# A change to a kernel

A Trainium2 kernel in Tile for eight cores. Each change is traced through the code before it is run; then its result is given, and at the end why.

## The inputs

From the reference program:

~~~python
kernel_name = 'mk_hybrid_d1_jaxref_r4_00306e'
~~~

The reference program's inputs, by name, type and shape, before any split over the cores:

~~~text
L0_attn_a_x: bfloat16 [1, 4096, 256]
L0_attn_a_Wq: bfloat16 [256, 256]
L0_attn_a_Wk: bfloat16 [256, 256]
L0_attn_a_Wv: bfloat16 [256, 256]
L0_attn_a_Wo: bfloat16 [256, 256]
L0_attn_a_bo: bfloat16 [256]
L0_attn_a_denom_bias: bfloat16 [1, 16, 1, 1]
L0_attn_b_q_proj_weight: bfloat16 [256, 256]
L0_attn_b_k_proj_weight: bfloat16 [256, 256]
L0_attn_b_v_proj_weight: bfloat16 [256, 256]
L0_attn_b_o_proj_weight: bfloat16 [256, 256]
L0_ffn_phi_w: bfloat16 [2048, 256]
L0_ffn_phi_b: bfloat16 [2048]
L0_ffn_expert_w: bfloat16 [64, 256, 256]
L0_ffn_expert_b: bfloat16 [64, 256]
~~~

## The kernel

This version passes the check below.

~~~python
from contextlib import ExitStack
import concourse.bass as bass
from concourse import mybir
BF = mybir.dt.bfloat16
F32 = mybir.dt.float32
ACTF = mybir.ActivationFunctionType
ALU = mybir.AluOpType
AX = mybir.AxisListType
ET = mybir.EngineType
G8 = [list(range(8))]
FULL = 0.97
def input_shard_spec():
    m = ("core_a", "core_b", "hbm")
    return {
        "L0_attn_a_denom_bias": (None, m, None, None),
        "L0_ffn_expert_w": (m, None, None),
        "L0_ffn_expert_b": (m, None),
    }
def kernel(tc, ins, outs):
    nc = tc.nc
    V, S, G, PE, SP = nc.vector, nc.scalar, nc.gpsimd, nc.tensor, nc.sync
    out = outs[0]
    PSUM = bass.MemoryType.PSUM
    st = ExitStack()
    const = st.enter_context(tc.tile_pool(name="const", bufs=1))
    work = st.enter_context(tc.tile_pool(name="work", bufs=2))
    psO = st.enter_context(tc.tile_pool(name="psO", bufs=1, space=PSUM))
    pools = {}
    def banks(name, bufs, side=False):
        if "pool" in pools:
            pools.pop("stack").close()
        pools["stack"] = ExitStack()
        pools["side"] = side
        pools["pool"] = pools["stack"].enter_context(tc.tile_pool(name=name, bufs=bufs, space=PSUM))
    turns = [0]
    def mt(shape, dtype, name):
        turns[0] ^= 1
        if turns[0] and pools.get("side"):
            return pools["pool"].tile(shape, dtype, name=name, tag="side")
        return psO.tile(shape, dtype, name=name, tag="misc")
    def bank(shape, dtype=F32):
        return pools["pool"].tile(shape, dtype, name="bank")
    def warm(n, after=None):
        ps = psO.tile([128, 512], F32, name="ops")
        if after is not None:
            PE.matmul(ps[:, 0:128], lhsT=after, rhs=after, start=True, stop=True, skip_group_check=True)
        for _ in range(n):
            PE.matmul(ps[:], lhsT=nomask[:, 0:128], rhs=nomask[:], start=True, stop=True, skip_group_check=True)
    def exchange(dst, src, repeat=None, rearrange=None):
        with tc.collective(replica_groups=G8, shared_outs=[dst], sems=1) as cc:
            (recv,) = cc.sems
            inc = cc.remote_dma_broadcast_einops(
                dst, src, remote_sem=recv, repeat=repeat, rearrange=rearrange
            )
            cc.wait_inc(recv, inc, acquire=[dst])
    pid = SP.partition_id()
    x_sb = [const.tile([128, 256], F32, name="x_sb%d" % t) for t in range(4)]
    x_ld = [const.tile([128, 256], BF, name="x_ld%d" % t) for t in range(4)]
    xv = ins["L0_attn_a_x"][0].rearrange("(t r p) d -> t r p d", r=8, p=128)
    for t in range(4):
        SP.dma_start(out=x_ld[t][:], in_=xv[t, bass.ds(pid, 1)].rearrange("o p d -> (o p) d"))
    wn = {}
    wns = const.tile([128, 8, 2, 256], BF, name="wns", tag="wn")
    for key, nm, eng in (
        ("qA", "L0_attn_a_Wq", S), ("kA", "L0_attn_a_Wk", S), ("vA", "L0_attn_a_Wv", S),
        ("oA", "L0_attn_a_Wo", SP),
        ("qB", "L0_attn_b_q_proj_weight", None), ("kB", "L0_attn_b_k_proj_weight", None),
        ("vB", "L0_attn_b_v_proj_weight", None), ("oB", "L0_attn_b_o_proj_weight", None),
    ):
        t_ = wns[:, len(wn)]
        wn[key] = t_
        if eng is not None:
            eng.dma_start(out=t_, in_=ins[nm][:, :].rearrange("(o p) i -> p o i", p=128))
    phn = const.tile([128, 16, 256], BF, name="phn", tag="XTX")
    phb = const.tile([128, 2048], BF, name="phb")
    G.memset(phb[:], 0.0)
    ew = const.tile([128, 8, 2, 256], BF, name="ew")
    eb = const.tile([128, 2, 256], BF, name="eb")
    def late_loads():
        S.dma_start(out=phn[:], in_=ins["L0_ffn_phi_w"][:, :].rearrange("(o p) i -> p o i", p=128))
        S.dma_start(out=phb[0:1, :], in_=ins["L0_ffn_phi_b"][:].partition_broadcast(1))
        yield 2
        for key, nm in (("qB", "L0_attn_b_q_proj_weight"), ("kB", "L0_attn_b_k_proj_weight"),
                        ("vB", "L0_attn_b_v_proj_weight"), ("oB", "L0_attn_b_o_proj_weight")):
            SP.dma_start(out=wn[key], in_=ins[nm][:, :].rearrange("(o p) i -> p o i", p=128))
        SP.dma_start(out=ew[:], in_=ins["L0_ffn_expert_w"][:, :, :].rearrange("n (k p) h -> p n k h", p=128))
        for n in range(8):
            SP.dma_start(out=eb[32 * (n % 4):32 * (n % 4) + 32, n // 4, :],
                         in_=ins["L0_ffn_expert_b"][n].partition_broadcast(32))
        for t in range(4):
            yield 1
            add_bias(t)
    def add_bias(t):
        G.tensor_tensor(out=x_sb[t][:], in0=x_ld[t][:], in1=bo[:], op=ALU.add)
    bo = const.tile([128, 256], BF, name="bo")
    SP.dma_start(out=bo[:], in_=ins["L0_attn_a_bo"][:].partition_broadcast(128))
    db_ld = const.tile([128, 2], BF, name="db_ld")
    SP.dma_start(out=db_ld[:], in_=ins["L0_attn_a_denom_bias"][0, :, 0, 0].partition_broadcast(128))
    edb = const.tile([128, 2], F32, name="edb")
    def diag_fill(ap, pattern, base):
        G.affine_select(out=ap, in_=ap, pattern=pattern, compare_op=ALU.not_equal, fill=1.0,
                        base=base, channel_multiplier=1)
    ident = const.tile([128, 128], BF, name="ident")
    V.memset(ident[:], 0.0)
    diag_fill(ident[:], [[-1, 128]], 0)
    ones = const.tile([128, 128], BF, name="ones")
    V.memset(ones[:], 1.0)
    mhalf = const.tile([128, 4], F32, name="mhalf")
    V.memset(mhalf[:], -0.5)
    tri = const.tile([128, 4, 128], BF, name="tri")
    V.memset(tri[:], 0.0)
    G.affine_select(out=tri[:], in_=tri[:], pattern=[[0, 4], [1, 128]], compare_op=ALU.is_ge, fill=-1e30,
                    base=0, channel_multiplier=-1)
    nomask = const.tile([128, 512], BF, name="nomask")
    V.memset(nomask[:], 0.0)
    QA = [const.tile([128, 8, 128], BF, name="QA%d" % t) for t in range(2)] * 2
    KA = [const.tile([128, 8, 128], BF, name="KA%d" % t) for t in range(2)] * 2
    VA = [const.tile([128, 8, 2, 32], BF, name="VA%d" % t) for t in range(4)]
    U32 = mybir.dt.uint32
    for t in range(4):
        if t < 2:
            V.memset(QA[t][:].bitcast(U32), 0)
            V.memset(KA[t][:].bitcast(U32), 0)
            for u in range(4):
                V.memset(KA[t][:, :, 32 * u + 16:32 * u + 18], 1.0)
        V.memset(VA[t][:].bitcast(U32), 0)
        G.memset(VA[t][:, :, :, 16:17], 1.0)
    fold = const.tile([128, 64], BF, name="fold")
    G.memset(fold[:], 0.0)
    diag_fill(fold[:], [[-1, 64]], 0)
    diag_fill(fold[:], [[-1, 64]], -64)
    QT = [const.tile([128, 8, 128], BF, name="QT%d" % t) for t in range(4)]
    KT = [const.tile([128, 8, 128], BF, name="KT%d" % t) for t in range(4)]
    S.activation(out=edb[:], in_=db_ld[:], func=ACTF.Exp)
    WT = {a: const.tile([128, 2, 8, 3, 32], BF, name="WT" + a) for a in "AB"}
    WoT = {a: const.tile([32, 8, 256], BF, name="WoT" + a) for a in "AB"}
    phT = const.tile([128, 2, 2048], BF, name="phT")
    def prep_qkv(a):
        for qi, q in enumerate("qkv"):
            w = wn[q + a]
            ps = bank([128, 2, 256], BF) if a == "A" else mt([128, 2, 256], BF, name="wps")
            for i in range(2):
                for o in range(2):
                    PE.transpose(ps[:, i, o * 128:(o + 1) * 128], w[:, o, i * 128:(i + 1) * 128], ident[:])
            src = ps[:].rearrange("p i (s c) -> p i s c", c=32)
            if a == "A":
                S.copy(out=WT[a][:, :, :, qi, :], in_=src)
            else:
                V.tensor_copy(out=WT[a][:, :, :, qi, :], in_=src)
            yield 1
    def prep_o(a):
        w = wn["o" + a]
        for rr in range(2):
            ps = mt([32, 4, 256], BF, name="wps2")
            for r in range(4):
                for o in range(2):
                    PE.transpose(ps[:, r, o * 128:(o + 1) * 128],
                                 w[:, o, (rr * 4 + r) * 32:(rr * 4 + r) * 32 + 32], ident[:])
            V.tensor_copy(out=WoT[a][:, rr * 4:rr * 4 + 4, :], in_=ps[:])
            yield 1
    def prep_phi():
        for i in range(2):
            for h in range(2):
                ps = mt([128, 1024], BF, name="wps3")
                for o in range(8):
                    PE.transpose(ps[:, o * 128:(o + 1) * 128], phn[:, h * 8 + o, i * 128:(i + 1) * 128], ident[:])
                V.tensor_copy(out=phT[:, i, h * 1024:(h + 1) * 1024], in_=ps[:])
                yield 1
    def ln_stats(xin):
        stats = work.tile([128, 6], F32, name="stats")
        mv = work.tile([128, 2], F32, name="mv")
        rstd = work.tile([128, 1], F32, name="rstd")
        V.bn_stats(out=stats[:], in_=xin)
        V.bn_aggr(out=mv[:], in_=stats[:])
        V.tensor_scalar(out=rstd[:], in0=mv[:, 1:2], scalar1=1e-5, scalar2=None, op0=ALU.add)
        G.tensor_tensor(out=rstd[:], in0=rstd[:], in1=mhalf[:, 0:1], op=ALU.pow)
        return mv, rstd
    def ln_norm(t, xin, st_):
        mv, rstd = st_
        xn = work.tile([128, 256], BF, name="xn%d" % t, bufs=1)
        V.tensor_scalar(out=xn[:], in0=xin, scalar1=mv[:, 0:1], scalar2=rstd[:],
                        op0=ALU.subtract, op1=ALU.mult)
        return xn
    def ln_turn(t, xn, ps, eng=None):
        for i in range(2):
            PE.transpose(ps[:, i], xn[:, i * 128:(i + 1) * 128], ident[:])
        xT = work.tile([128, 2, 128], BF, name="xT%d" % t, bufs=1)
        if eng is S:
            S.copy(out=xT[:], in_=ps[:])
        else:
            V.tensor_copy(out=xT[:], in_=ps[:])
        return xT
    RXt = [const.tile([128, 8, 96], BF, name="RX%d" % t) for t in range(2)]
    RX23 = const.tile([128, 8, 2, 96], BF, name="RX23")
    RX = [RXt[0][:], RXt[1][:], RX23[:, :, 0], RX23[:, :, 1]]
    def front_sum(a, t):
        if a == "A":
            return None
        ps = bank([128, 256])
        combine_mm(t, ps[:])
        return ps
    def front_stats(a, t, ps):
        xin = x_ld[t][:]
        if a == "B":
            V.tensor_tensor(out=x_sb[t][:], in0=x_sb[t][:], in1=ps[:], op=ALU.add)
            xin = x_sb[t][:]
        return xin, ln_stats(xin)
    def front_norm(a, t, ps):
        return ln_norm(t, *front_stats(a, t, ps))
    def qkv(a, xT, hf, ps, TXt, eng):
        for i in range(2):
            PE.matmul(ps[:], lhsT=xT[:, i], rhs=WT[a][:, i, 4 * hf:4 * hf + 4].rearrange("p s q c -> p (s q c)"),
                      start=(i == 0), stop=(i == 1))
        dst = TXt[:, 4 * hf:4 * hf + 4, :]
        if eng is S:
            S.copy(out=dst, in_=ps[:].rearrange("p (s c) -> p s c", c=96))
        else:
            V.tensor_copy(out=dst, in_=ps[:].rearrange("p (s c) -> p s c", c=96))
    def front_qkv(a, t, xn, TXt):
        xT = ln_turn(t, xn, bank([128, 2, 128], BF), S)
        if a == "A":
            warm(2)
        for hf in range(2):
            qkv(a, xT, hf, bank([128, 384]), TXt, S)
    def front_rest(a, xs, TX):
        for i in range(2):
            xT = ln_turn(2 + i, xs[i], mt([128, 2, 128], BF, name="xtp"))
            yield 1
            for hf in range(2):
                qkv(a, xT, hf, mt([128, 384], F32, name="qkvps"), TX[:, :, i], V)
                yield 1
        exchange(RX23[:].rearrange("p r t f -> p r (t f)"), TX[:].rearrange("p r t f -> p r (t f)"),
                 rearrange="R p S f -> S p R f")
        yield 4
    def turn(src, dst, t, eng=None):
        ps = bank([128, 8, 128], BF) if t == 0 else mt([128, 8, 128], BF, name="btp")
        for u in range(8):
            PE.transpose(ps[:, u], src[t][:, u], ident[:])
        if eng is S:
            S.copy(out=dst[t][:], in_=ps[:])
        else:
            V.tensor_copy(out=dst[t][:], in_=ps[:])
    def row_max(t, QAv):
        neg = work.tile([128, 128], F32, name="neg", tag="xt", bufs=1)
        V.memset(neg[:], 0.0)
        G.affine_select(out=neg[:], in_=neg[:], pattern=[[-1, 128]], compare_op=ALU.is_ge, fill=-1e30,
                        base=0, channel_multiplier=1)
        for T in range(8):
            for h in range(2):
                rows = slice(32 * h, 32 * h + 16)
                nk = 8 * t + T + 1
                mxs = work.tile([128, 9], F32, name="mxs")
                n = 0
                for k0 in range(0, nk, 4):
                    w = min(4, nk - k0)
                    ps = mt([128, 512], F32, name="rmp")
                    PE.matmul(ps[:, 0:w * 128], lhsT=QT[t][rows, T],
                              rhs=KT[k0 // 8][rows, k0 % 8:k0 % 8 + w].rearrange("p t c -> p (t c)"),
                              start=True, stop=True)
                    if k0 + w == nk:
                        d = slice((w - 1) * 128, w * 128)
                        V.tensor_tensor(out=ps[:, d], in0=ps[:, d], in1=neg[:], op=ALU.add)
                    V.tensor_reduce(out=mxs[:, n:n + 1], in_=ps[:, 0:w * 128], axis=AX.X, op=ALU.max)
                    n += 1
                m = work.tile([128, 1], F32, name="mrow")
                hi = work.tile([128, 2], BF, name="mhi")
                V.tensor_reduce(out=m[:], in_=mxs[:, 0:n], axis=AX.X, op=ALU.max)
                V.tensor_scalar(out=hi[:, 0:1], in0=m[:], scalar1=-1.0, scalar2=None, op0=ALU.mult)
                V.scalar_tensor_tensor(out=hi[:, 1:2], in0=m[:], scalar=-1.0, in1=hi[:, 0:1],
                                       op0=ALU.mult, op1=ALU.subtract)
                for u in range(2):
                    V.tensor_copy(out=QAv[:, T, u, h, 16:18], in_=hi[:])
    def build(a, t):
        QAv = QA[t][:].rearrange("p T (u h c) -> p T u h c", u=2, h=2)
        KAv = KA[t][:].rearrange("p T (u h c) -> p T u h c", u=2, h=2)
        Rq = RX[t][:, :, 0:32].rearrange("p T (h c) -> p T h c", c=16)
        Rk = RX[t][:, :, 32:64].rearrange("p T (h c) -> p T h c", c=16)
        Rv = RX[t][:, :, 64:96].rearrange("p T (h c) -> p T h c", c=16)
        while pending(("build", t - 1)) or t > 1 and pending("front"):
            yield 1
        for u in range(2):
            (V if t == 0 else G).tensor_copy(out=KAv[:, :, u, :, 0:16], in_=Rk)
        for u in range(2):
            if t == 0:
                S.copy(out=QAv[:, :, u, :, 0:16], in_=Rq)
            else:
                G.tensor_copy(out=QAv[:, :, u, :, 0:16], in_=Rq)
        G.tensor_copy(out=VA[t][:, :, :, 0:16], in_=Rv)
        if a == "B" and not slow:
            own = work.tile([128, 8, 2, 16], F32, name="own", tag="thb", bufs=1)
            V.tensor_tensor(out=own[:], in0=Rq, in1=Rk, op=ALU.mult)
            owns = work.tile([128, 8, 2], F32, name="owns", bufs=1)
            V.tensor_reduce(out=owns[:], in_=own[:], axis=AX.X, op=ALU.add)
            for u in range(2):
                V.tensor_scalar(out=QAv[:, :, u, :, 16], in0=owns[:], scalar1=-1.0, scalar2=-240.0,
                                op0=ALU.mult, op1=ALU.add)
        yield 2
        turn(KA, KT, t)
        yield 1
        turn(QA, QT, t, S if t == 0 else None)
        if slow:
            row_max(t, QAv)
            turn(QA, QT, t)
        yield 1
    OS = {}
    CHK = const.tile([128, 960], F32, name="CHK")
    DEN = CHK[:, 0:128].rearrange("p (a j k) -> p a j k", a=2, j=8)
    TOT = CHK[:, 128:192].rearrange("p (j k) -> p j k", j=8)
    SD = CHK[:, 192:704].rearrange("p (a t n) -> p a t n", a=2, t=4)
    SC = CHK[:, 704:960].rearrange("p (a t n) -> p a t n", a=2, t=4)
    slow = False
    queue, other = [], []
    named = {}
    deferred = []
    def flush(due=1 << 30):
        while deferred and deferred[0][0] <= due:
            deferred.pop(0)[1]()
    clock = [0]
    def push(gen, name=None, front=False, to=None):
        ent = [gen, clock[0]]
        to = queue if to is None else to
        if front:
            to.insert(0, ent)
        else:
            to.append(ent)
        if name is not None:
            named[name] = ent
    def drain(name):
        ent = named.pop(name, None)
        for q in (queue, other):
            if ent in q:
                flush()
                for _ in ent[0]:
                    flush()
                q.remove(ent)
    def pending(name):
        return named.get(name) in queue or named.get(name) in other
    balance = [0]
    cols = [0]
    class Counted:
        def matmul(self, out, lhsT, rhs, **kw):
            cols[0] += rhs.free_size() * rhs.partition_size() // 128
            return nc.tensor.matmul(out, lhsT=lhsT, rhs=rhs, **kw)
        def transpose(self, out, in_, idn):
            cols[0] += in_.free_size()
            return nc.tensor.transpose(out, in_, idn)
    PE = Counted()
    def tick(n):
        clock[0] += 1
        tick_steps(n)
    def tick_steps(n):
        before = cols[0]
        flush(clock[0])
        step(queue, True)
        step(other, False)
    def step(q, one):
        before = cols[0]
        for ent in list(q):
            if ent in q and ent[1] <= clock[0]:
                try:
                    ent[1] = clock[0] + (next(ent[0]) or 1)
                except StopIteration:
                    if ent in q:
                        q.remove(ent)
                if one and cols[0] > before:
                    break
    def attention(a):
        ai = "AB".index(a)
        caps = (3, 2) if a == "A" else (3, 3)
        flat = []
        for j in range(8):
            flat.append(("D1", j, 0, None))
            flat.append(("D2", j, 1, None))
            units = [(u % 2, u // 2) for u in range(8 * j)]
            first = 2 if a == "A" else 3
            m = -(-(8 * j + 3 - first) // sum(caps)) if j else 0
            sizes = list(caps) * m
            sizes[0:1] = [first] * len(sizes[0:1])
            if a == "B":
                sizes = [3] * (8 * j // 3) + [8 * j % 3] * (8 * j % 3 > 0)
            spare = sum(sizes) - 8 * j
            for p in range(len(sizes) - 1, 0, -1):
                if spare and sizes[p] == 3:
                    sizes[p] -= 1
                    spare -= 1
            assert sum(sizes) == 8 * j
            b = 0
            for n in sizes:
                grp = sorted(units[b:b + n])
                b += n
                flat.append(("off", j, int(b == n and a == "A"), grp))
            if a == "A" and not sizes:
                flat.append(("off", j, 1, []))
            if sizes or a == "A":
                flat[-1] = ("last",) + flat[-1][1:]
        bufs, b = [], 0
        for gr in flat:
            if gr[0] == "D1" and a == "A":
                b = 0
            bufs.append(b)
            b ^= 1
        def q_ap(g, j, lo, hi=4):
            r0 = 4 * (j % 2)
            return QT[j // 2][32 * g:32 * g + 32, r0 + lo:r0 + hi].rearrange("p t c -> p (t c)")
        def k_ap(g, kt):
            return KT[kt // 8][32 * g:32 * g + 32, kt % 8]
        def pieces(kind):
            if kind == "D1":
                return ([(h, d, 512 * h + 128 * d, 128, d, d + 1) for d in range(4) for h in range(2)]
                        + [(0, 1, 1024, 256, 2, 4)])
            return ([(h, d, 512 * h + off, w, lo, 4) for d, off, w, lo in ((0, 0, 384, 1), (2, 384, 128, 3))
                     for h in range(2)] + [(1, 1, 1024, 256, 2, 4)] * (a == "B"))
        def columns(gr):
            kind, j, gi, units = gr
            if kind in ("D1", "D2"):
                return 1280 if kind == "D1" or a == "B" else 1024
            return 1024 + 256 if gi else 512 * len(units)
        def do_qk(gr, i):
            kind, j, gi, units = gr
            b = bufs[i]
            ps = pools["pool"].tile([128, 512 * caps[b]], F32, name="sps%d" % b)
            if kind in ("off", "last"):
                for i, (h, kt) in enumerate(units):
                    g = (2 * kt + h) % 4
                    PE.matmul(ps[:, i * 512:(i + 1) * 512], lhsT=k_ap(g, kt), rhs=q_ap(g, j, 0),
                              start=True, stop=True, skip_group_check=True)
                if gi:
                    PE.matmul(ps[:, 1024:1280], lhsT=k_ap(3, 4 * j + 1), rhs=q_ap(3, j, 2), start=True, stop=True,
                              skip_group_check=True)
                return ps
            for h, d, off, w, lo, hi in pieces(kind):
                g = h + 2 * (w == 256)
                PE.matmul(ps[:, off:off + w], lhsT=k_ap(g, 4 * j + d), rhs=q_ap(g, j, lo, hi),
                          start=(off == 1024 or d == 0), stop=(kind == "D2" or w == 256), skip_group_check=True)
            if kind == "D1":
                for hh in range(2):
                    PE.matmul(ps[:, 512 * hh:512 * hh + 512], lhsT=ident[:],
                              rhs=tri[:].rearrange("p d c -> p (d c)"), start=False, stop=True, skip_group_check=True)
            return ps
        def vmax(o, i0, i1):
            V.tensor_tensor(out=o, in0=i0, in1=i1, op=ALU.max)
        def do_exp(gr, ps):
            kind, j, gi, units = gr
            n = columns(gr)
            pt = work.tile([128, 1536], BF, name="pt", bufs=5)
            lo = 0 if units is None or units else 1024
            S.activation(out=pt[:, lo:n], in_=ps[:, lo:n], func=ACTF.Exp, scale=0.25)
            return pt
        M, held = {}, {}
        def do_max(gr, pt):
            kind, j, gi, units = gr
            if kind == "D1":
                held["acc"] = work.tile([128, 2048], BF, name="acc")
                held["D1"] = pt
                held["live"] = set()
                M[j] = held["acc"][:, 512:1536].rearrange("p (h q) -> p h q", h=2)
                return
            m, acc, live = M[j], held["acc"], held["live"]
            if kind == "D2":
                d1 = held.pop("D1")
                t1 = d1[:, 0:1024].rearrange("p (h q) -> p h q", h=2)
                d2 = pt[:, 0:1024].rearrange("p (h q) -> p h q", h=2)
                vmax(m[:, :, 128:512], t1[:, :, 128:512], d2[:, :, 0:384])
                V.tensor_copy(out=m[:, :, 0:128], in_=t1[:, :, 0:128])
                vmax(m[:, 0, 256:512], m[:, 0, 256:512], d1[:, 1024:1280])
                vmax(m[:, :, 384:512], m[:, :, 384:512], d2[:, :, 384:512])
                return
            if gi:
                vmax(m[:, 1, 256:512], m[:, 1, 256:512], pt[:, 1024:1280])
            hs = [h for h, _ in units]
            if not hs:
                return
            lo = 512 if hs[0:2] == [0, 1] else 0
            n = 512 * len(hs)
            x = {0: 0, 1: 1536}.get(hs[1] if len(hs) == 3 else None)
            if x is not None and x not in live:
                live.add(x)
                vmax(acc[:, 512:1536], acc[:, 512:1536], pt[:, 512 - lo:1536 - lo])
                V.tensor_copy(out=acc[:, x:x + 512], in_=pt[:, x - lo:x - lo + 512])
            else:
                vmax(acc[:, lo:lo + n], acc[:, lo:lo + n], pt[:, 0:n])
            if kind == "last":
                for x in sorted(live):
                    h = x // 1536
                    vmax(m[:, h], m[:, h], acc[:, x:x + 512])
        def do_pv(gr, pt, ops, started):
            kind, j, gi, units = gr
            if kind in ("off", "last"):
                lst = [((2 * kt + h) % 4, h, kt, i * 512, 512, 0, 4) for i, (h, kt) in enumerate(units)]
                if gi:
                    lst.append((1 + 2 * (j > 0), 1, 4 * j + 1, 1024, 256, 2, 4))
            else:
                lst = [(h + 2 * (j > 0 and w != 128), h, 4 * j + d, off, w, lo, hi) for h, d, off, w, lo, hi in pieces(kind)]
            for g, h, kt, off, w, lo, hi in lst:
                PE.matmul(ops[32 * g:32 * g + 32, 128 * lo:128 * hi], lhsT=VA[kt // 8][:, kt % 8, h],
                          rhs=pt[:, off:off + w], start=g not in started, stop=True,
                          skip_group_check=True)
                started.add(g)
        def finish(j, osb):
            rows = 64 if j == 0 else 128
            yield 1
            fps = mt([128, 4, 2, 32], F32, name="fps")
            for t in range(4):
                PE.matmul(fps[:, t], lhsT=osb[0:rows, t * 128:(t + 1) * 128], rhs=fold[0:rows], start=True, stop=True)
            on = work.tile([128, 4, 2, 32], F32, name="on")
            V.tensor_copy(out=on[:], in_=fps[:])
            den = DEN[:, ai, j].rearrange("p (t h) -> p t h", h=2)
            G.tensor_copy(out=den, in_=on[:, :, :, 16])
            rden = work.tile([128, 4, 2], F32, name="rden")
            if a == "A":
                yield 2
                mps = mt([128, 2, 4, 128], BF, name="mps")
                for h in range(2):
                    for t in range(4):
                        PE.transpose(mps[:, h, t], M[j][:, h, t * 128:(t + 1) * 128], ident[:])
                pm = work.tile([128, 2, 4], F32, name="pm")
                V.tensor_reduce(out=pm[:], in_=mps[:], axis=AX.X, op=ALU.max)
                tot = TOT[:, j].rearrange("p (t h) -> p t h", h=2)
                for h in range(2):
                    V.scalar_tensor_tensor(out=tot[:, :, h], in0=pm[:, h], scalar=edb[:, h:h + 1],
                                           in1=on[:, :, h, 16], op0=ALU.mult, op1=ALU.add)
                V.reciprocal(out=rden[:], in_=tot)
            else:
                V.reciprocal(out=rden[:], in_=on[:, :, :, 16])
            ob = work.tile([128, 4, 2, 16], BF, name="ob")
            V.tensor_tensor(out=ob[:], in0=on[:, :, :, 0:16],
                            in1=rden[:].unsqueeze(3).broadcast_to([128, 4, 2, 16]), op=ALU.mult)
            yield 3 if a == "A" else 2
            tps = mt([32, 4, 128], BF, name="tps")
            for t in range(4):
                PE.transpose(tps[:, t], ob[:, t].rearrange("p h c -> p (h c)"), ident[:])
            if j % 2 == 0:
                OS[j // 2] = work.tile([32, 8, 128], BF, name="OS")
            V.tensor_copy(out=OS[j // 2][:, 4 * (j % 2):4 * (j % 2) + 4], in_=tps[:])
        pss = {}
        def qk(i):
            for t in range(1, flat[i][1] // 2 + 1):
                if t > 1:
                    drain("front")
                drain(("build", t))
            pss[i] = do_qk(flat[i], i)
        qk(0)
        qk(1)
        ops, started = None, None
        for i, gr in enumerate(flat):
            kind, j = gr[0:2]
            pt = do_exp(gr, pss.pop(i))
            if i + 2 < len(flat):
                qk(i + 2)
            if ops is None:
                ops, started = psO.tile([128, 512], F32, name="ops"), set()
            do_pv(gr, pt, ops, started)
            fill = min(4, -(balance[0] // 128))
            if fill > 0:
                PE.matmul(ops[0:32, 0:128 * fill], lhsT=VA[0][:, 0, 0], rhs=nomask[:, 0:128 * fill], start=False,
                          stop=True, skip_group_check=True)
                balance[0] += 128 * fill
            before = cols[0]
            end = kind == "last" or kind == "D2" and j == 0 and a == "B"
            if end:
                rows = 64 if j == 0 else 128
                osb = work.tile([128, 512], BF, name="osb")
                V.tensor_copy(out=osb[0:rows], in_=ops[0:rows])
                ops = None
            if a == "A":
                do_max(gr, pt)
            if end:
                if j >= 2:
                    drain(("finish", j - 2))
                drain(("finish", j - 1))
                push(finish(j, osb), ("finish", j), front=True)
                if j % 2:
                    if j < 7:
                        push(post(a, j // 2), ("post", j // 2))
                        if j == 3:
                            push(early(a), "early")
                            if a == "A" and not slow:
                                push(prep_qkv("B"))
                                push(prep_o("B"))
            tick(1)
            side = cols[0] - before
            exp_ns, pe_ns = 210 + 0.73 * columns(gr), 750 + 0.55 * side
            balance[0] = min(600, balance[0] + side + 128 * len(gr[3] or "0123") + 512
                             - int(FULL * max(exp_ns, pe_ns)))
        drain(("finish", 7))
        OT = spread(3)
        while queue or other or deferred:
            tick(1)
        return OT
    E = [const.tile([128, 2048], BF, name="E%d" % t) for t in range(4)]
    D = E[0:3] + [const.tile([128, 2048], BF, name="D3")]
    CT = const.tile([128, 16, 4, 128], BF, name="CT")
    xns = {}
    ys = []
    xTs = {}
    def logits(ps, xT, q):
        for i in range(2):
            PE.matmul(ps[:], lhsT=xT[:, i], rhs=phT[:, i, q * 512:(q + 1) * 512], start=(i == 0), stop=False)
        PE.matmul(ps[:], lhsT=ones[:], rhs=phb[:, q * 512:(q + 1) * 512], start=False, stop=True)
    def project(a, t, OT, ps):
        for r in range(8):
            PE.matmul(ps, lhsT=OT[:, r], rhs=WoT[a][:, r], start=(r == 0), stop=(r == 7))
        V.tensor_tensor(out=x_sb[t][:], in0=x_sb[t][:], in1=ps, op=ALU.add)
    def spread(t):
        OT = work.tile([32, 8, 128], BF, name="OT")
        exchange(OT[:], OS[t][:], rearrange="R p S f -> S p R f")
        return OT
    def expo(t, q, ps):
        if slow:
            shifted_exp(t, q, ps)
        else:
            S.activation(out=E[t][:, q * 512:(q + 1) * 512], in_=ps, func=ACTF.Exp)
    def post(a, t):
        ai = "AB".index(a)
        while pending(("finish", 2 * t + 1)):
            yield 1
        drain(("finish", 2 * t + 1))
        drain(("prep_o", a))
        OT = spread(t)
        yield 5
        ps = mt([128, 256], F32, name="opps")
        project(a, t, OT, ps[:])
        st_ = ln_stats(x_sb[t][:])
        yield 2
        xns[t] = xn = ln_norm(t, x_sb[t][:], st_)
        yield 2
        xTs[t] = ln_turn(t, xn, mt([128, 2, 128], BF, name="xtp"))
        drain("prep_phi")
        yield 1
        for q in range(4):
            ps = mt([128, 512], F32, name="lps2")
            logits(ps, xTs[t], q)
            deferred.append((clock[0] + (2 if a == "A" else 1), lambda q=q, ps=ps: expo(t, q, ps[:])))
            yield 1
        yield 2
        push(post_b(a, t), ("post_b", t), to=other)
    def post_b(a, t):
        ai = "AB".index(a)
        while any(pending((p, u)) for p in ("post", "post_b", "turn") for u in range(t)):
            yield 1
        eng = V if a == "B" else G
        Ev = E[t][:].rearrange("p (n k) -> p n k", k=32)
        Dv = D[t][:].rearrange("p (n k) -> p n k", k=32)
        Cn = cn[t] = work.tile([128, 2048], BF, name="Cn", bufs=1)
        Ec = E[t]
        if slow:
            Ec = Cn
            shifted_exp_c(t, Cn)
        Ecv, Cv = (z[:].rearrange("p (n k) -> p n k", k=32) for z in (Ec, Cn))
        with nc.allow_low_precision("softmax sums"):
            c1 = work.tile([128, 1024], BF, name="c1", tag="s1", bufs=1)
            for q in range(2):
                w = slice(512 * q, 512 * q + 512)
                eng.tensor_tensor(out=c1[:, w], in0=Ec[:, w], in1=Ec[:, 1024 + 512 * q:1536 + 512 * q], op=ALU.add)
                yield 1
            c2 = work.tile([128, 512], BF, name="c2", bufs=1)
            eng.tensor_tensor(out=c2[:], in0=c1[:, 0:512], in1=c1[:, 512:1024], op=ALU.add)
            yield 1
            s1 = work.tile([128, 64, 16], BF, name="s1", bufs=1)
            for q in range(2):
                e = slice(32 * q, 32 * q + 32)
                eng.tensor_tensor(out=s1[:, e], in0=Ev[:, e, 0:16], in1=Ev[:, e, 16:32], op=ALU.add)
                yield 1
            s2 = work.tile([128, 64, 8], BF, name="s2", bufs=1)
            eng.tensor_tensor(out=s2[:], in0=s1[:, :, 0:8], in1=s1[:, :, 8:16], op=ALU.add)
            V.tensor_reduce(out=SC[:, ai, t], in_=c2[:].rearrange("p (n k) -> p k n", k=32), axis=AX.X, op=ALU.add)
            rsc = work.tile([128, 32], BF, name="rsc")
            V.reciprocal(out=rsc[:], in_=SC[:, ai, t])
            yield 2
            V.tensor_reduce(out=SD[:, ai, t], in_=s2[:], axis=AX.X, op=ALU.add)
            rsd = work.tile([128, 64], F32, name="rsd")
            V.reciprocal(out=rsd[:], in_=SD[:, ai, t])
            for q in range(4):
                e = slice(16 * q, 16 * q + 16)
                G.tensor_tensor(out=Cv[:, e], in0=Ecv[:, e], in1=rsc[:].unsqueeze(1).broadcast_to([128, 16, 32]),
                                op=ALU.mult)
                yield 1
            for q in range(4):
                e = slice(16 * q, 16 * q + 16)
                G.tensor_tensor(out=Dv[:, e], in0=Ev[:, e], in1=rsd[:, e].unsqueeze(2).broadcast_to([128, 16, 32]),
                                op=ALU.mult)
                yield 1
        push(turn_both(t), ("turn", t))
    def turn_both(t):
        for h in range(2):
            turn_c(t, h)
            yield 1
    def post_last(a, OT):
        ai = "AB".index(a)
        t = 3
        warm(5, OS[3][:, 0])
        ps = bank([128, 256])
        project(a, t, OT, ps[:])
        warm(7)
        xns[t] = xn = ln_norm(t, x_sb[t][:], ln_stats(x_sb[t][:]))
        xTs[t] = ln_turn(t, xn, bank([128, 2, 128], BF))
        XT_ = const.tile([128, 8, 512], BF, name="XT_", tag="XTX")
        Ev = E[t][:].rearrange("p (n k) -> p n k", k=32)
        Dv = D[t][:].rearrange("p (n k) -> p n k", k=32)
        rsd = work.tile([128, 64], F32, name="rsd")
        warm(2)
        for q in range(4):
            ps = bank([128, 512])
            logits(ps, xTs[t], q)
            expo(t, q, ps[:])
        for q in range(4):
            e = slice(16 * q, 16 * q + 16)
            V.tensor_reduce(out=SD[:, ai, t, e], in_=Ev[:, e], axis=AX.X, op=ALU.add)
            V.reciprocal(out=rsd[:, e], in_=SD[:, ai, t, e])
            (G if q == 1 else V).tensor_tensor(out=Dv[:, e], in0=Ev[:, e],
                                              in1=rsd[:, e].unsqueeze(2).broadcast_to([128, 16, 32]), op=ALU.mult)
        for q in range(4):
            for s_ in (2 * q, 2 * q + 1):
                ps = bank([128, 512])
                for u in range(2):
                    c = 2 * s_ + u
                    for i, tt in enumerate((2, 3)):
                        PE.matmul(ps[:, 256 * u:256 * u + 256], lhsT=D[tt][:, c * 128:(c + 1) * 128], rhs=xns[tt][:],
                                  start=(i == 0), stop=(i == 1), skip_group_check=True)
                if s_ in (3, 7):
                    V.tensor_copy(out=XT_[:, s_], in_=ps[:])
                else:
                    S.copy(out=XT_[:, s_], in_=ps[:])
        XR = const.tile([128, 8, 512], BF, name="XR", tag="XR")
        exchange(XR[:], XT_[:], rearrange="R p S f -> S p R f")
        return XR
    xe = const.tile([128, 512], F32, name="xe")
    def early(a):
        while any(pending((p, t)) for t in range(2) for p in ("post", "post_b", "turn")):
            yield 1
        XT_ = const.tile([128, 8, 512], BF, name="XT_", tag="XTX")
        XR = const.tile([128, 8, 512], BF, name="XR", tag="XR")
        yield 2
        for s_ in range(8):
            ps = mt([128, 2, 256], F32, name="xps")
            for u in range(2):
                c = 2 * s_ + u
                for t in range(2):
                    PE.matmul(ps[:, u], lhsT=D[t][:, c * 128:(c + 1) * 128], rhs=xns[t][:], start=(t == 0), stop=(t == 1))
            V.tensor_copy(out=XT_[:, s_], in_=ps[:].rearrange("p u d -> p (u d)"))
            yield 1
        exchange(XR[:], XT_[:], rearrange="R p S f -> S p R f")
        yield 5
        ps = mt([128, 512], F32, name="xes")
        for r in range(8):
            PE.matmul(ps[:], lhsT=ident[:], rhs=XR[:, r], start=(r == 0), stop=(r == 7))
        V.tensor_copy(out=xe[:], in_=ps[:])
    mcs = {}
    def shifted_exp(t, q, ps):
        md = work.tile([128, 16], F32, name="md")
        lt = work.tile([128, 512], F32, name="lt", tag="xt", bufs=1)
        V.tensor_reduce(out=md[:], in_=ps[:].rearrange("p (n k) -> p n k", k=32), axis=AX.X, op=ALU.max)
        V.tensor_tensor(out=lt[:].rearrange("p (n k) -> p n k", k=32), in0=ps[:].rearrange("p (n k) -> p n k", k=32),
                        in1=md[:].unsqueeze(2).broadcast_to([128, 16, 32]), op=ALU.subtract)
        S.activation(out=E[t][:, q * 512:(q + 1) * 512], in_=lt[:], func=ACTF.Exp)
        mq = work.tile([128, 32], F32, name="mq")
        V.tensor_reduce(out=mq[:], in_=ps[:].rearrange("p (n k) -> p k n", k=32), axis=AX.X, op=ALU.max)
        if q == 0:
            mcs[t] = work.tile([128, 32], F32, name="mc")
            V.tensor_copy(out=mcs[t][:], in_=mq[:])
        else:
            V.tensor_tensor(out=mcs[t][:], in0=mcs[t][:], in1=mq[:], op=ALU.max)
    def shifted_exp_c(t, dst):
        for q in range(4):
            ps = mt([128, 512], F32, name="lps2")
            logits(ps, xTs[t], q)
            lt = work.tile([128, 512], F32, name="lt", tag="xt", bufs=1)
            V.tensor_tensor(out=lt[:].rearrange("p (n k) -> p n k", k=32),
                            in0=ps[:].rearrange("p (n k) -> p n k", k=32),
                            in1=mcs[t][:].unsqueeze(1).broadcast_to([128, 16, 32]), op=ALU.subtract)
            S.activation(out=dst[:, q * 512:(q + 1) * 512], in_=lt[:], func=ACTF.Exp)
    cn = {}
    def sums_c(t, eng):
        Cn = cn[t] = work.tile([128, 2048], BF, name="Cn", bufs=1)
        Ec = E[t]
        if slow:
            Ec = Cn
            shifted_exp_c(t, Cn)
        c1 = work.tile([128, 1024], BF, name="c1", tag="s1", bufs=1)
        eng.tensor_tensor(out=c1[:], in0=Ec[:, 0:1024], in1=Ec[:, 1024:2048], op=ALU.add)
        c2 = work.tile([128, 512], BF, name="c2", bufs=1)
        eng.tensor_tensor(out=c2[:], in0=c1[:, 0:512], in1=c1[:, 512:1024], op=ALU.add)
        return c2
    def scale_c(ai, t, c2, eng):
        V.tensor_reduce(out=SC[:, ai, t], in_=c2[:].rearrange("p (n k) -> p k n", k=32), axis=AX.X, op=ALU.add)
        rsc = work.tile([128, 32], BF, name="rsc")
        V.reciprocal(out=rsc[:], in_=SC[:, ai, t])
        eng.tensor_tensor(
            out=cn[t][:].rearrange("p (n k) -> p n k", k=32),
            in0=(cn[t] if slow else E[t])[:].rearrange("p (n k) -> p n k", k=32),
            in1=rsc[:].unsqueeze(1).broadcast_to([128, 64, 32]), op=ALU.mult)
    def turn_c(t, h):
        ps = mt([128, 8, 128], BF, name="ctp")
        for c in range(8):
            PE.transpose(ps[:, c], cn[t][:, (8 * h + c) * 128:(8 * h + c + 1) * 128], ident[:])
        V.tensor_copy(out=CT[:, 8 * h:8 * h + 8, t], in_=ps[:])
    def post_c_last(a):
        with nc.allow_low_precision("softmax sums"):
            scale_c("AB".index(a), 3, sums_c(3, V), V)
    def turn_c_last():
        for h in range(2):
            ps = bank([128, 8, 128], BF)
            for c in range(8):
                PE.transpose(ps[:, c], cn[3][:, (8 * h + c) * 128:(8 * h + c + 1) * 128], ident[:])
            S.copy(out=CT[:, 8 * h:8 * h + 8, 3], in_=ps[:])
    def experts2(a, XR):
        yb = work.tile([128, 512], BF, name="yb", bufs=1)
        warm(10)
        sp = bank([128, 2, 256])
        for r in range(8):
            PE.matmul(sp[:].rearrange("p u d -> p (u d)"), lhsT=ident[:], rhs=XR[:, r], start=(r == 0), stop=(r == 7))
        xt = work.tile([128, 2, 256], F32, name="xt", bufs=1)
        V.tensor_tensor(out=xt[:].rearrange("p u d -> p (u d)"), in0=sp[:].rearrange("p u d -> p (u d)"), in1=xe[:],
                        op=ALU.add)
        V.tensor_scalar(out=xt[:], in0=xt[:], scalar1=-33000.0, scalar2=65000.0, op0=ALU.max, op1=ALU.min)
        stats = work.tile([128, 2, 6], F32, name="stats2")
        mv = work.tile([128, 2, 2], F32, name="mv2")
        rstd = work.tile([128, 2], F32, name="rstd2")
        for u in range(2):
            V.bn_stats(out=stats[:, u], in_=xt[:, u])
            V.bn_aggr(out=mv[:, u], in_=stats[:, u])
        V.tensor_scalar(out=rstd[:], in0=mv[:, :, 1], scalar1=1e-5, scalar2=None, op0=ALU.add)
        G.tensor_tensor(out=rstd[:], in0=rstd[:], in1=mhalf[:, 0:2], op=ALU.pow)
        for u in range(2):
            V.tensor_scalar(out=xt[:, u], in0=xt[:, u], scalar1=mv[:, u, 0:1], scalar2=rstd[:, u:u + 1],
                            op0=ALU.subtract, op1=ALU.mult)
        thb = work.tile([128, 2, 256], BF, name="thb", bufs=1)
        S.activation(out=thb[:], in_=xt[:], func=ACTF.Tanh)
        turn_c_last()
        warm(6)
        tp = bank([128, 2, 256], BF)
        for i in range(2):
            for u in range(2):
                PE.transpose(tp[:, i, u * 128:(u + 1) * 128], thb[:, u, i * 128:(i + 1) * 128], ident[:])
        thT = work.tile([128, 2, 256], BF, name="thT", bufs=1)
        V.tensor_copy(out=thT[:], in_=tp[:])
        warm(2)
        yp = bank([128, 2, 256])
        for n in range(8):
            for i in range(2):
                PE.matmul(yp[32 * (n % 4):32 * (n % 4) + 32, n // 4], lhsT=thT[:, i, n * 32:(n + 1) * 32],
                          rhs=ew[:, n, i], start=(i == 0), stop=(i == 1), skip_group_check=True)
        V.tensor_tensor(out=yb[:], in0=yp[:].rearrange("p u d -> p (u d)"), in1=eb[:].rearrange("p u d -> p (u d)"), op=ALU.add)
        YR = const.tile([128, 8, 512], BF, name="YR", tag="XR")
        exchange(YR[:], yb[:], repeat="R p f -> S p R f")
        ys.append(YR)
        warm(16)
    def in_range(dst):
        ok = work.tile([128, 960], BF, name="ok", tag="s1", bufs=1)
        V.tensor_scalar(out=ok[:], in0=CHK[:], scalar1=1e35, scalar2=None, op0=ALU.is_le)
        V.scalar_tensor_tensor(out=ok[:], in0=CHK[:], scalar=1e-30, in1=ok[:], op0=ALU.is_ge, op1=ALU.mult)
        okm = work.tile([128, 1], BF, name="okm")
        V.tensor_reduce(out=okm[:], in_=ok[:], axis=AX.X, op=ALU.min)
        V.tensor_scalar(out=dst, in0=okm[:].broadcast_to([128, 2]), scalar1=0.5, scalar2=None, op0=ALU.is_lt)
    def out_of_range(flags):
        ps = mt([128, 8], F32, name="flp")
        PE.matmul(ps[:], lhsT=ones[:], rhs=flags, start=True, stop=True)
        fl = work.tile([128, 1], F32, name="fl")
        V.tensor_reduce(out=fl[:], in_=ps[:], axis=AX.X, op=ALU.add)
        fi = work.tile([128, 1], mybir.dt.int32, name="fi")
        V.tensor_copy(out=fi[:], in_=fl[:])
        return nc.values_load(fi[0:1, 0:1], min_val=0, max_val=1024)
    def combine_mm(t, ps):
        Y = ys[-1][:].rearrange("p r (u d) -> p r u d", u=2)
        for c in range(16):
            PE.matmul(ps, lhsT=CT[:, c, t], rhs=Y[:, c // 2, c % 2], start=(c == 0), stop=(c == 15))
    def network():
        for a in "AB":
            TX = [work.tile([128, 8, 96], BF, name="TX%d" % t, bufs=1) for t in range(2)]
            TX23 = work.tile([128, 8, 2, 96], BF, name="TX23", bufs=1)
            if a == "A":
                banks("tail0", 6)
            with tc.manual_schedule(engines={ET.PE, ET.DVE, ET.Activation}):
                if a == "A":
                    if slow:
                        for t in range(4):
                            add_bias(t)
                    else:
                        warm(7)
                        for _ in prep_qkv("A"):
                            pass
                        warm(2)
                sums = [front_sum(a, t) for t in range(2)]
                xs = [front_norm(a, t, sums[t]) for t in range(2)]
                for t in range(2):
                    front_qkv(a, t, xs[t], TX[t][:])
                    exchange(RX[t], TX[t][:], rearrange="R p S f -> S p R f")
                sums += [front_sum(a, t) for t in range(2, 4)]
                warm(4 if a == "A" else 1)
                for _ in build(a, 0):
                    pass
                sts = [front_stats(a, t, sums[t]) for t in range(2, 4)]
                xs = [ln_norm(t, *sts[t - 2]) for t in range(2, 4)]
            push(build(a, 1), ("build", 1))
            push(front_rest(a, xs, TX23), "front")
            for t in range(2, 4):
                push(build(a, t), ("build", t))
            if a == "A" and not slow:
                push(late_loads(), to=other)
                push(prep_o("A"), ("prep_o", "A"))
                push(prep_phi(), "prep_phi")
            banks("psS" + a, 1, side=(a == "A"))
            with tc.manual_schedule(engines={ET.PE, ET.Activation, ET.DVE, ET.Pool}):
                OT = attention(a)
            banks("tail" + a, 6)
            with tc.manual_schedule(engines={ET.PE, ET.DVE}):
                XR = post_last(a, OT)
                post_c_last(a)
                experts2(a, XR)
        ov = out[0].rearrange("(t r p) d -> t p r d", r=8, p=128)
        fo = [work.tile([128, 514], BF, name="fo%d" % i, bufs=1) for i in range(2)]
        FO = [const.tile([128, 8, 514], BF, name="FO%d" % i, tag=("XTX", "wn")[i]) for i in range(2)]
        V.memset(fo[0][:, 512:514], 0.0)
        in_range(fo[1][:, 512:514])
        for i in range(2):
            for h in range(2):
                t = 2 * i + h
                ps = bank([128, 256])
                combine_mm(t, ps[:])
                V.tensor_tensor(out=fo[i][:, 256 * h:256 * h + 256], in0=x_sb[t][:], in1=ps[:], op=ALU.add)
            exchange(FO[i][:], fo[i][:], repeat="R p f -> S p R f")
            for h in range(2):
                (SP, S)[h].dma_start(out=ov[2 * i + h], in_=FO[i][:, :, 256 * h:256 * h + 256])
        pools["stack"].close()
        pools.clear()
        return FO[1][:, :, 512]
    bad = out_of_range(network())
    slow = True
    with tc.If(bad > 0):
        network()
    st.close()
~~~

## The check

Each version is built for the chip and then run in the instruction-level simulator with its race detector on. The run must end, and the outputs must be finite and agree with the reference within bounds. A version can fail by a data race, a semaphore race, a deadlock, NaN or inf, wrong values, a read of memory that it has not written, or a refusal by the build. The simulator fills memory that was never written with NaN and refuses most reads of bytes that still belong to an earlier tile. Tile gives a tile its slot at its first write; tiles of one tag take their slots in the order in which the code first writes them, while other ready work may be reordered; a deadlock over slots is found when the kernel is built.

## Change 1, to the kernel above

~~~diff
--- before.py
+++ after.py
@@ -216,14 +216,16 @@
             S.copy(out=dst, in_=ps[:].rearrange("p (s c) -> p s c", c=96))
         else:
             V.tensor_copy(out=dst, in_=ps[:].rearrange("p (s c) -> p s c", c=96))
-    def front_qkv(a, t, xn, TXt):
-        xT = ln_turn(t, xn, bank([128, 2, 128], BF), S)
-        if a == "A":
-            warm(2)
-        for hf in range(2):
-            qkv(a, xT, hf, bank([128, 384]), TXt, S)
     def front_rest(a, xs, TX):
         for i in range(2):
+            if i and a == "B":
+                for lo in range(0, 16, 8):
+                    ps = mt([128, 256], F32, name="cps")
+                    combine_mm(3, ps[:], lo, lo + 8, True)
+                    V.tensor_tensor(out=x_sb[3][:], in0=x_sb[3][:], in1=ps[:], op=ALU.add)
+                    yield 1
+                xs[1] = ln_norm(3, x_sb[3][:], ln_stats(x_sb[3][:]))
+                yield 2
             xT = ln_turn(2 + i, xs[i], mt([128, 2, 128], BF, name="xtp"))
             yield 1
             for hf in range(2):
@@ -623,10 +625,10 @@
         st_ = ln_stats(x_sb[t][:])
         yield 2
         xns[t] = xn = ln_norm(t, x_sb[t][:], st_)
-        yield 2
+        yield 3 if a == "A" else 2
         xTs[t] = ln_turn(t, xn, mt([128, 2, 128], BF, name="xtp"))
         drain("prep_phi")
-        yield 1
+        yield 3 if a == "A" else 1
         for q in range(4):
             ps = mt([128, 512], F32, name="lps2")
             logits(ps, xTs[t], q)
@@ -860,10 +862,11 @@
         fi = work.tile([128, 1], mybir.dt.int32, name="fi")
         V.tensor_copy(out=fi[:], in_=fl[:])
         return nc.values_load(fi[0:1, 0:1], min_val=0, max_val=1024)
-    def combine_mm(t, ps):
+    def combine_mm(t, ps, lo=0, hi=16, part=False):
         Y = ys[-1][:].rearrange("p r (u d) -> p r u d", u=2)
-        for c in range(16):
-            PE.matmul(ps, lhsT=CT[:, c, t], rhs=Y[:, c // 2, c % 2], start=(c == 0), stop=(c == 15))
+        for c in range(lo, hi):
+            PE.matmul(ps, lhsT=CT[:, c, t], rhs=Y[:, c // 2, c % 2], start=(c == (lo if part else 0)),
+                      stop=(c == (hi - 1 if part else 15)))
     def network():
         for a in "AB":
             TX = [work.tile([128, 8, 96], BF, name="TX%d" % t, bufs=1) for t in range(2)]
@@ -882,15 +885,33 @@
                         warm(2)
                 sums = [front_sum(a, t) for t in range(2)]
                 xs = [front_norm(a, t, sums[t]) for t in range(2)]
-                for t in range(2):
-                    front_qkv(a, t, xs[t], TX[t][:])
-                    exchange(RX[t], TX[t][:], rearrange="R p S f -> S p R f")
-                sums += [front_sum(a, t) for t in range(2, 4)]
-                warm(4 if a == "A" else 1)
-                for _ in build(a, 0):
+                first = build(a, 0)
+                xT = ln_turn(0, xs[0], bank([128, 2, 128], BF), S)
+                warm(2)
+                for hf in range(2):
+                    qkv(a, xT, hf, bank([128, 384]), TX[0][:], S)
+                exchange(RX[0], TX[0][:], rearrange="R p S f -> S p R f")
+                if a == "B":
+                    sums.append(bank([128, 256]))
+                    combine_mm(2, sums[2][:], 0, 8)
+                xT = ln_turn(1, xs[1], bank([128, 2, 128], BF), S)
+                if a == "B":
+                    combine_mm(2, sums[2][:], 8, 16)
+                else:
+                    warm(2)
+                next(first)
+                for hf in range(2):
+                    qkv(a, xT, hf, bank([128, 384]), TX[1][:], S)
+                exchange(RX[1], TX[1][:], rearrange="R p S f -> S p R f")
+                warm(3 if a == "A" else 1)
+                for _ in first:
                     pass
-                sts = [front_stats(a, t, sums[t]) for t in range(2, 4)]
-                xs = [ln_norm(t, *sts[t - 2]) for t in range(2, 4)]
+                sts = front_stats(a, 2, sums[-1])
+                if a == "A":
+                    sts3 = front_stats(a, 3, None)
+                xs[0] = ln_norm(2, *sts)
+                if a == "A":
+                    xs[1] = ln_norm(3, *sts3)
             push(build(a, 1), ("build", 1))
             push(front_rest(a, xs, TX23), "front")
             for t in range(2, 4):
~~~

### Trace

1. Hunks in diff order.
 - `front_qkv` goes. `front_rest` gains, for `i == 1` in B, two partial combines: tag "misc" tile "cps", `x_sb[3]`, `xn3`.
 - `post`: two waits become 3 ticks in A.
 - `combine_mm` gains `lo`, `hi`, `part`.
 - `network`: the front is interleaved. It uses generator `first`, `sums[2]` (a "bank" tile), TX[0]/TX[1], RX[0]/RX[1]; the t=3 sum leaves this block in B.

2. Accumulation flags. `combine_mm(2, sums[2][:], 0, 8)` has start at c=0 and no stop; `(…, 8, 16)` has no start and stops at c=15. Between them two transposes from `ln_turn(1, …)` write another bank. The Trainium skill says a start clears the bits of its own bank and quadrants only, so partial sum 0–7 survives. With `part=True`, calls 0–8 and 8–16 each start and stop (c=0,7 and c=8,15), and V adds each into `x_sb[3]`. The 16 terms appear once each, so the total matches the old single sum up to fp32 rounding.

3. Names and indices. In A `sums = [None, None]`, so `sums[-1]` is None, and `front_stats` for A reads `x_ld`. In B `sums.append` makes index 2, and `sums[-1]` is that tile. `first` first tests `pending(("build", -1))`: `named.get` gives None, None is in neither list, and `t > 1` is false. `next(first)` therefore goes straight to the copies and stops at `yield 2`.

4. `xs` aliasing. In B `xs[1]` is xn1 on entering `front_rest`; is it used by mistake for t=3? The i=1 trip assigns `xs[1] = ln_norm(3, …)` before `ln_turn(2 + i, xs[i], …)`. In A `xs[1] = ln_norm(3, *sts3)` is set beforehand. In both, xn1 was consumed by the earlier `ln_turn(1, …)`.

5. "bank" slots in B (6): b0,b1 sums; b2 turn 0; b3,b4 qkv 0; b5 `sums[2]`; b6 turn 1; b7,b8 qkv 1; b9 KA; b10 QA. b5 is read by V only in `front_stats(a, 2, …)`, after b10. Tiles b6–b10 can take the five other slots, whose readers are all emitted earlier.

6. The slow branch adds b11: `turn(QA, QT, t)` runs again after `row_max`. Does b11 need b5's slot? A strict ring of six would put it there, and V's evacuation of b11 precedes V's read of b5, giving a cycle. Slots come, however, from a pool of free ones: b0–b4 and b6–b9 have readers already emitted, so at least four slots can be freed for b11. That gives no cycle on the described allocation.

7. Engine orders in the front. S in B: xT0 copy, two qkv 0 copies, xT1 copy, two QAv copies (they wait for exchange 0), two qkv 1 copies. V: KAv copies wait for exchange 0. Exchange 0 needs TX[0] from every core, written earlier in each program. Nothing before it waits on RX[1] or TX[1]. Exchange 1 now follows those waits, and `build(a, 1)`, which reads RX[1], is pushed later still. Every edge points forward.

8. Earlier writes by `next(first)`. KA[0], QA[0] and VA[0] are rewritten before TX[1] exists. Their last readers are A's PE transposes (KA/QA shared with t=2) and A's `do_pv` and fill matmuls, all in the preceding attention. `own` takes tag "thb" from A's `thb`, whose readers are the transposes in `experts2`, emitted before. S's QAv copies and V's writes of column 16 cover disjoint elements.

9. Late read of `ys[-1]` and CT. `combine_mm(3, …)` now runs inside attention B. YR holds the single "XR" slot, and `early("B")` writes a new XR tile. Could early's exchange come first? `early` is pushed at the end of j=3. The D1 group of j=4 is reached by `qk(i + 2)` two groups sooner, where `range(1, 3)` runs `drain("front")` at t=2. So all 16 reads of YR are emitted before `early` exists. CT column 3 is next written by `turn_c_last`, at the tail; `turn_c` writes columns 0–2 only.

10. `x_sb[3]`. The two adds precede `project(a, 3, …)` in `post_last` and the final output add, with only LN statistics and the LN normalisation between. G's pow for `rstd` sits behind `build(a, 1)`'s G copies, which wait on the already sent exchange 1. The "stats", "mv" and "rstd" tags have two buffers; the new use consumes its own at once, beside at most post(0)'s open pair.

11. "cps" in the one-slot "misc" tag. PSUM in attention B is 3+3 banks plus ops and misc, eight in all. Each cps tile is written, then read by V in the same step, before `yield 1`. Deferred logits in B are due one tick later, and `flush(clock[0])` precedes `step`; a drain also calls `flush()` before each resume. At most one PE step of `queue` runs per tick, so no later misc tile is queued ahead of its predecessor's reader.

12. The A delays. Expo is due at +2 with two alternating slots (side, misc), and logits still `yield 1` apart, so the tick-2 flush still precedes reuse. In the slow branch `row_max` takes many such tiles in one step: build(2)'s falls near tick 21, and post(0)'s logits move, by a rough estimate, from about 27 to about 30, farther away. The last exp is due at +2, while post_b is pushed after `yield 1` and `yield 2`. `early` and `post_b` wait on `pending`, and the closing `while queue or other or deferred` empties everything before `post_last`.

13. The extra `warm(2)` in B writes the "ops" tile from zeroed `nomask`; A's last ops reader is emitted long before. V's new add has one PSUM input and one SBUF input, which is legal.

14. Weighing: no fault follows. The riskiest new access is the read of YR by `combine_mm(3, …)` during attention B, closed by `drain("front")` in `qk` ahead of the push of `early`. The remaining doubt is the slow branch's b11 in step 6. Forecast: the version should pass.

Verdict before the run: it passes the check (chance of passing: 81 in 100).

### Result

The version passed the check.

## Why change 1 passed

A near version deadlocked:

~~~text
concourse.bass_interp.DeadlockException: Deadlock detected!
Tile fps_3060 (needed by I-3061, InstMatmult from kernel.py::344) is waiting for a slot of tag 'misc' of pool 'psO' (bufs=1); all of that tag's slots are held by cps_3035.
If the tiles on a line above must be live at the same time, raise bufs= for their tag or give some of them another tag.
Core 0, ins I-3062, InstMatmult from kernel.py::344 deadlocked waiting for instruction I-3061, InstMatmult from kernel.py::344 to start in instruction I-3062
Core 0, ins I-3063, InstMatmult from kernel.py::344 deadlocked waiting for instruction I-3061, InstMatmult from kernel.py::344 to start in instruction I-3063
[cut]
~~~

From that version to this one:

~~~diff
--- before.py
+++ after.py
@@ -220,9 +220,10 @@
         for i in range(2):
             if i and a == "B":
-                ps = mt([128, 256], F32, name="cps")
                 for lo in range(0, 16, 8):
-                    combine_mm(3, ps[:], lo, lo + 8)
+                    ps = mt([128, 256], F32, name="cps")
+                    combine_mm(3, ps[:], lo, lo + 8, True)
+                    V.tensor_tensor(out=x_sb[3][:], in0=x_sb[3][:], in1=ps[:], op=ALU.add)
                     yield 1
-                xs[1] = front_norm(a, 3, ps)
+                xs[1] = ln_norm(3, x_sb[3][:], ln_stats(x_sb[3][:]))
                 yield 2
             xT = ln_turn(2 + i, xs[i], mt([128, 2, 128], BF, name="xtp"))
@@ -862,8 +863,9 @@
         V.tensor_copy(out=fi[:], in_=fl[:])
         return nc.values_load(fi[0:1, 0:1], min_val=0, max_val=1024)
-    def combine_mm(t, ps, lo=0, hi=16):
+    def combine_mm(t, ps, lo=0, hi=16, part=False):
         Y = ys[-1][:].rearrange("p r (u d) -> p r u d", u=2)
         for c in range(lo, hi):
-            PE.matmul(ps, lhsT=CT[:, c, t], rhs=Y[:, c // 2, c % 2], start=(c == 0), stop=(c == 15))
+            PE.matmul(ps, lhsT=CT[:, c, t], rhs=Y[:, c // 2, c % 2], start=(c == (lo if part else 0)),
+                      stop=(c == (hi - 1 if part else 15)))
     def network():
         for a in "AB":
~~~

The tightest place is the t=3 combine that now runs inside attention B in `front_rest`. Its tile "cps" shares `psO`'s tag "misc", which has `bufs=1`. In attention B `banks("psS" + a, 1, side=(a == "A"))` leaves the side pool off, so every `mt` tile takes that one slot.

A generator in B may therefore not `yield` between the first write of a misc tile and the emission of its last reader, unless that reader is deferred to a `flush` that runs before the next step, as `post` does for its logits. `finish` is pushed with `front=True`, so its step that writes `fps` may come in between.

The passing lines keep to this. Each half takes its own `ps = mt([128, 256], F32, name="cps")`, and `V.tensor_tensor(out=x_sb[3][:], in0=x_sb[3][:], in1=ps[:], op=ALU.add)` stands before `yield 1`. `part=True` makes each half a complete accumulation group, so the halves sum correctly.

The near version allocated `ps` once before the loop, yielded after each half, and read it only in `front_norm(a, 3, ps)`. Its message shows the result: `fps_3060` waits for the 'misc' slot held by `cps_3035`. The `cps` reader on V was held behind those `fps` matmuls by the manual order: through the second half of the combine on PE if `fps` came after the first half, or through V's copy of `fps` if it came after the second. The cut message does not say which, but in both cases the slot could not be freed.

On a chip. No chip run of this version is shown, and a pass in the simulator leaves that open.

The trace in hindsight. The forecast was right. Step 11 decided it: one misc slot in B, and each cps read by V "in the same step, before `yield 1`". That is the exact line whose absence deadlocked the near version. Step 2 covered the other half, the flags of the partial sums. Step 9's order of `drain("front")` before `early` recounts correctly: the first group of j=4 is asked for two groups ahead, and t=2 drains "front".

Step 12's ticks "near tick 21" and "from about 27 to about 30" are estimates with no count shown; no run shows them. Step 6 rested on the slot pool choosing any free slot for the slow branch's eleventh-index tile. The pass settles that the build finds no cycle there.

To carry over. When work is moved into a generator interleaved with others that share a one-slot PSUM tag, check that no `yield` falls between a tile's first write and its last reader, unless that reader is sure to be emitted before any other step; if an accumulation is split there, check each part's start and stop flags.
